# A change to a kernel

A Trainium2 kernel in raw Bass. Each change is traced through the code before it is run; then its result is given, and at the end why.

## The inputs

From the reference program:

~~~python
kernel_name = 'mk_recurrent_d1_jaxref_r8_f075e5'
~~~

The reference program's inputs, by name, type and shape:

~~~text
L0_attn_x: float32 [2, 1024, 128]
L0_attn_W_in: float32 [384, 128]
L0_attn_conv_w: float32 [192, 4]
L0_attn_conv_b: float32 [192]
L0_attn_W_gates: float32 [384, 192]
L0_attn_b_gates: float32 [384]
L0_attn_forget_base: float32 [192]
L0_attn_W_out: float32 [128, 192]
L0_ffn_Wqkv: float32 [6, 128, 3072]
L0_ffn_q_scale: float32 [6, 64]
L0_ffn_k_scale: float32 [6, 64]
L0_ffn_Wo: float32 [6, 1024, 128]
L0_ffn_ln_g: float32 [6, 128]
L0_ffn_ln_b: float32 [6, 128]
L0_ffn_W1: float32 [6, 128, 682]
L0_ffn_b1: float32 [6, 682]
L0_ffn_W2: float32 [6, 341, 128]
L0_ffn_b2: float32 [6, 128]
~~~

## The kernel

This version passes the check below. Parts that the changes do not touch are left out, as marked.

~~~python
import math
from contextlib import ExitStack
import numpy as np
import concourse.bass as bass
from concourse import mybir
F32 = mybir.dt.float32
I32 = mybir.dt.int32
ALU = mybir.AluOpType
ACT = mybir.ActivationFunctionType
AX = mybir.AxisListType
P = 128
B, SEQ, DIM = 2, 1024, 128
TILES = SEQ // P
HIDDEN, CONV_K = 192, 4
HID_LO, HID_HI = P, HIDDEN - P
DEPTH, HEADS, DH, WINDOW = 6, 16, 64, 32
INNER = HEADS * DH
HP = HEADS // 2
FF = int(DIM * 4 * 2 / 3)
FF_CHUNKS = [(c, min(P, FF - c)) for c in range(0, FF, P)]
QK_SCALE = 8.0
MASKED = -1e30
# ... lines 23 to 30 stand in the diff
def valid(step):
    return not isinstance(step, int) or 0 <= step < STEPS
def qn_order(i):
    order = []
# ... lines 35 to 48 stand in the diff
    for b in range(B):
        if valid(i - 2):
            order += [("probs", b, f) for f in range(2)]
        if valid(i - 1):
            order += [("qk", b, f) for f in range(4)]
    return order
def pv_order(i):
    order = []
# ... lines 57 to 63 stand in the diff
    if isinstance(i, int):
        n = sum(len(order(k)) for k in range(i)) + order(i).index(what)
        return n % 2, n // 2 + 1
    full = order(LOOP)
    n = sum(len(order(k)) for k in range(LOOP)) + full.index(what)
    return n % 2, (i - LOOP) * (len(full) // 2) + (n // 2 + 1)
def exists(order, i, what):
    return not isinstance(i, int) or (i >= 0 and what in order(i))
def build(nc, a):
    with ExitStack() as ctx:
        def sb(name, shape, dt=F32):
            return ctx.enter_context(nc.sbuf_tensor(name, shape, dt))
        def sem(name):
            return ctx.enter_context(nc.semaphore(name))
        x = sb("x", [P, B, 1 + SEQ])
        xmid = sb("xmid", [P, B, 1 + SEQ])
# ... lines 80 to 86 left out
def recurrent_branch(nc, a, x, branch, ident, eps_col, s_const):
    with ExitStack() as ctx:
        def sb(name, shape, dt=F32):
            return ctx.enter_context(nc.sbuf_tensor(name, shape, dt))
        def sem(name):
            return ctx.enter_context(nc.semaphore(name))
# ... lines 93 to 129 left out
        with nc.Block() as block:
# ... lines 131 to 239 left out
            def _(act):
# ... lines 241 to 257 left out
                for g in range(3):
                    s.activation(sig_in[:, g, :], ps[:, 2 * g:2 * g + 2, :].rearrange("p a b -> p (a b)"), ACT.Sigmoid,
                                 bias=par[:, g // 2, 6:7], scale=1.0).then_inc(s_i, 1)
# ... lines 261 to 272 left out
            def _(pe):
# ... lines 274 to 289 left out
                def from_y(c0):
                    for half in range(2):
                        cols = slice(half * COLS, (half + 1) * COLS)
# ... lines 293 to 309 left out
                for b in range(B):
                    hi = slice(HID_HI * b, HID_HI * (b + 1))
                    for half in range(2):
                        cols = slice(half * COLS, (half + 1) * COLS)
# ... lines 314 to 316 left out
def layers(nc, a, x, xmid, ident):
    with ExitStack() as ctx:
        def sb(name, shape, dt=F32):
            return ctx.enter_context(nc.sbuf_tensor(name, shape, dt))
        def sem(name):
            return ctx.enter_context(nc.semaphore(name))
        def per_stream(name, shape):
            return [sb(f"{name}{b}", shape) for b in range(B)]
        wqkv = sb("wqkv", [P, 3 * INNER])
# ... lines 326 to 332 stand in the diff
        first = sb("first", [P, TILES, WINDOW])
        centre_w = sb("centre_w", [P, P])
        mean_col = sb("mean_col", [P, 1])
        ones = sb("ones", [P, P])
        tab = sb("tab", [P, 4, DH])
        xs = per_stream("xs", [P, P])
        qk = per_stream("qk", [P, 2 * INNER])
# ... lines 340 to 350 left out
        pbd = sb("pbd", [P, HP, 2, 2, 2, WINDOW])
        oT = sb("oT", [P, HP, 2, 2 * WINDOW])
        fx, fc, fsq, fxn, diag = (sb(n, [P, B, P]) for n in ("fx", "fc", "fsq", "fxn", "diag"))
        hid = sb("hid", [P, len(FF_CHUNKS), B, P])
        ps_qn = [ctx.enter_context(nc.psum_tensor(f"ps_qn{i}", [P, COLS], F32)) for i in range(2)]
        ps_tr = [ctx.enter_context(nc.psum_tensor(f"ps_tr{i}", [P, COLS], F32)) for i in range(2)]
        ps_s = ctx.enter_context(nc.psum_tensor("ps_s", [P, HP, 2, 2 * WINDOW], F32))
        ps_pv = [ctx.enter_context(nc.psum_tensor(f"ps_pv{i}", [P, COLS], F32)) for i in range(2)]
        DOWN = slice(P, P + B * P)
# ... lines 360 to 366 stand in the diff
        def streams(name):
            return [sem(f"{name}{b}") for b in range(B)]
        tab_ready = sem("tab_ready")
        xs_ready, ss_sum, ss_ready, newton = map(streams, ("xs_ready", "ss_sum", "ss_ready", "newton"))
        rotated, added, qk_ready = map(streams, ("rotated", "added", "qk_ready"))
        v_carried, v_moved = map(streams, ("v_carried", "v_moved"))
        k_carried = streams("k_carried")
        s_full, s_read = sem("scores_filled"), sem("scores_read")
        max_ready, shifted, exp_ready, sum_ready, rec_ready, probs_ready = map(streams, (
            "max_ready", "shifted", "exp_ready", "sum_ready", "rec_ready", "probs_ready"))
        fx_ready, diag_ready, fxn_ready, gel_ready = map(sem, (
            "fx_ready", "diag_ready", "fxn_ready", "gelu_ready"))
        NEWTON = 11
        def layer_of(step):
            return step // TILES
        def cols(step, lead):
            return bass.ds((step % TILES) * P + lead, P)
        def at(step):
            return bass.ds(step % TILES, 1)
# ... lines 386 to 398 stand in the diff
                half(i, 1)
            with eng.Fori(LOOP, STEPS) as i:
                half(i, 0)
                half(i, 1)
            for i in range(STEPS, STEPS + DRAIN):
                half(i, 0)
                half(i, 1)
        with nc.Block() as block:
            @block.sync
            def _(sp):
                def load_wqkv(l, part):
                    c = slice(part * INNER, (part + 1) * INNER)
# ... lines 411 to 421 stand in the diff
                sp.dma_start(scales[:, :, :].rearrange("p l d -> p (l d)"), a["scales"].partition_broadcast(P)).then_inc(consts, 16)
# ... lines 423 to 429 stand in the diff
                        return
                    if isinstance(j, int) and j == 0:
                        sp.wait_ge(cleared, 1)
                    else:
                        wait_fill(sp, pv_full, pv_order, i, ("pv", b, 3))
                    sp.dma_start(v_back[b][0:WINDOW, :], v_own[b][P - WINDOW:P, :]).then_inc(v_carried[b], 16)
                    wait_fill(sp, qn_done, qn_order, j, ("qkv", b, 5))
                    sp.dma_start(v_back[b][WINDOW:P, :], v_new[b][0:P - WINDOW, :]).then_inc(v_moved[b], 16)
                    sp.wait_ge(v_carried[b], (j + 1) * 16)
                    sp.dma_start(v_own[b][:, :], v_new[b][:, :]).then_inc(v_moved[b], 16)
                def load_next_wqkv(l):
                    i = l * TILES + TILES - 1
                    wait_fill(sp, qn_full, qn_order, i, ("qkv", 1, 1))
                    load_wqkv(l + 1, 0)
                    move_v(i, 1)
                    wait_fill(sp, qn_full, qn_order, i, ("qkv", 1, 3))
                    load_wqkv(l + 1, 1)
                    wait_fill(sp, qn_full, qn_order, i, ("qkv", 1, 5))
# ... lines 448 to 478 stand in the diff
                def flat(t):
                    return t[:, :, :].rearrange("p b t -> p (b t)")
                def next_bank(i, what):
                    bank, n = fill(qn_order, i, what)
                    ring_free(pe, qn_done, bank, n)
                    return bank
                def qkv(i, b, chunks):
                    if not valid(i):
                        return
                    if 0 in chunks:
                        pe.wait_ge(xs_ready[b], i + 1)
                    pe.wait_ge(wqkv_in[chunks[0] // 2], (layer_of(i) + 1) * 16)
                    for c in chunks:
                        bank = next_bank(i, ("qkv", b, c))
                        mm(ps_qn[bank][:, :], xs[b][:, :], wqkv[:, c * COLS:(c + 1) * COLS],
                           start=True, stop=True).then_inc(qn_full[bank], 1)
                def transpose_probs(i, b):
                    j = i - 2
                    if not valid(j):
                        return
# ... lines 499 to 505 stand in the diff
                        last.then_inc(tr_full[bank], 1)
                def transpose_qk(i, b):
                    j = i - 1
                    if not valid(j):
                        return
                    for f in range(4):
# ... lines 512 to 518 stand in the diff
                        last.then_inc(tr_full[bank], 1)
                def scores(i, b):
                    j = i - 1
# ... lines 522 to 528 stand in the diff
                        wait_prev(pe, s_read, 2 * j, j)
                    for hp in range(HP):
                        for u in range(2):
                            for odd in range(2):
                                w = 2 * u + odd
                                last = mm(ps_s[64 * odd:64 * odd + 64, hp, u, :],
                                          qbd[:, hp, w, :, :].rearrange("p h q -> p (h q)"),
                                          kT[b][:, hp, WINDOW * w:WINDOW * (w + 2)], start=True, stop=True)
                    last.then_inc(s_full, 1)
                def probs_v(i, b):
                    j = i - 2
                    if not valid(j):
                        return
                    pe.wait_ge(v_moved[b], (j + 1) * 32)
# ... lines 543 to 549 stand in the diff
                            hp, odd = 2 * f + m // 2, m % 2
                            v = (v_own if odd else v_back)[b]
# ... lines 552 to 561 stand in the diff
                        pe.wait_ge(wo_in, (layer_of(j) + 1) * 16)
                        for f in (2, 3):
                            wait_fill(pe, pv_done, pv_order, i, ("pv", b, f))
# ... lines 565 to 583 stand in the diff
                        return
                    pe.wait_ge(fx_ready, n + 1)
                    bank = next_bank(i, "centre")
                    mm(ps_qn[bank][:, 0:B * P], centre_w[:, :], flat(fx), start=True, stop=True).then_inc(qn_full[bank], 1)
                def ffn_up(i, c):
                    m = i - 4
# ... lines 590 to 596 stand in the diff
                    mm(ps_qn[bank][0:w, 0:B * P], w1[:, r:r + w], flat(fxn), start=True, stop=True)
                    mm(ps_qn[bank][0:w, B * P:2 * B * P], w1[:, FF + r:FF + r + w], flat(fxn),
                       start=True, stop=True).then_inc(qn_full[bank], 1)
# ... lines 600 to 617 stand in the diff
            @block.scalar
            def _(act):
# ... lines 620 to 622 left out
                def evac_probs(i, b):
                    j = i - 2
                    if not valid(j):
                        return
                    pi, pb = before(i, b)
                    wait_fill(act, pv_full, pv_order, pi, ("pv", pb, 3))
# ... lines 629 to 639 stand in the diff
                    for c in chunks:
                        bank, n = fill(qn_order, i, ("qkv", b, c))
                        act.wait_ge(qn_full[bank], n)
                        if c < 4:
                            if c == 0:
                                wait_prev(act, added[b], i * 2, i)
                            f(qk[b][:, c * COLS:(c + 1) * COLS], ps_qn[bank][:, :], ACT.Copy)
                            if c == 0:
                                wait_prev(act, ss_sum[b], i, i)
                            f(sq[b][:, c * COLS:(c + 1) * COLS], ps_qn[bank][:, :], ACT.Square).then_inc(qn_done[bank], 1)
# ... lines 650 to 653 left out
                def evac_pv(i, b):
# ... lines 655 to 659 left out
                    for k in range(4):
                        bank, n = fill(pv_order, i, ("pv", b, k))
                        act.wait_ge(pv_full[bank], n)
                        for h in range(2):
                            rows = slice(DH * h, DH * (h + 1))
                            last = f(oT[rows, 2 * k:2 * k + 2, :, :].rearrange("p m a c -> p (m a) c"),
                                     ps_pv[bank][rows, :].rearrange("p (x h c) -> p x h c", h=2, c=DH)[:, :, h, :], ACT.Copy)
                        last.then_inc(pv_done[bank], 1)
                def evac_qk(i, b):
# ... lines 669 to 675 left out
                    for k in range(2):
                        bank, n = fill(tr_order, i, ("qk", b, k))
                        act.wait_ge(tr_full[bank], n)
                        for h in range(2):
# ... lines 680 to 692 stand in the diff
                    act.wait_ge(shifted[b], j + 1)
                    f(pr[b][:, :, :, :], pr[b][:, :, :, :], ACT.Exp, scale=QK_SCALE).then_inc(exp_ready[b], 1)
                def ffn_square(i):
# ... lines 696 to 698 left out
                    bank, k = fill(qn_order, i, "centre")
                    act.wait_ge(qn_full[bank], k)
                    if not (isinstance(n, int) and n == 0):
                        wait_fill(act, pv_done, pv_order, i - 1, ("out", 1))
                    f(fc[:, :, :].rearrange("p b t -> p (b t)"), ps_qn[bank][:, 0:B * P], ACT.Copy)
                    if not (isinstance(n, int) and n == 0):
                        wait_fill(act, pv_full, pv_order, i - 1, ("out", 0))
                    f(fsq[:, :, :].rearrange("p b t -> p (b t)"), ps_qn[bank][:, 0:B * P], ACT.Square).then_inc(qn_done[bank], 1)
                def ffn_gelu(i, c):
                    m = i - 4
                    if not valid(m):
                        return
# ... lines 711 to 736 stand in the diff
            def _(dve):
                v = nc.vector
                def shift_in(i, b):
                    if not valid(i):
                        return
                    if not (isinstance(i, int) and i == 0):
                        wait_fill(dve, qn_full, qn_order, i - 1, ("qkv", b, 5))
                    v.tensor_copy(xs[b][0:64, :], x[0:64, b, cols(i, 1)])
                    v.tensor_copy(xs[b][64:P, :], x[64:P, b, cols(i, 0)]).then_inc(xs_ready[b], 1)
# ... lines 746 to 759 left out
                def sine(s, b, k):
                    if not valid(s):
                        return
                    if b:
                        dve.wait_ge(added[0], 2 * s + k + 1)
                    elif not (isinstance(s, int) and s == 0):
                        dve.wait_ge(added[1], 2 * (s - 1) + k + 1)
                    dve.wait_ge(tab_ready, s + 1)
                    part = slice(k * INNER, (k + 1) * INNER)
                    swapped = qk[b][:, part].rearrange("p (h s d) -> p h s d", s=2, d=DH // 2)[:, :, ::-1, :]
                    v.tensor_tensor(t2[:, part].rearrange("p (h s d) -> p h s d", s=2, d=DH // 2), swapped,
                                    tab[:, 2 * k + 1:2 * k + 2, :].rearrange("p o (s d) -> p o s d", s=2)
                                    .broadcast_to([P, HEADS, 2, DH // 2]), ALU.mult).then_inc(rotated[b], 1)
                def cosine(s, b, k):
                    if not valid(s):
                        return
                    dve.wait_ge(rotated[b], 4 * s + 2 * k + 1)
                    src = qk[b][:, k * INNER:(k + 1) * INNER].rearrange("p (h d) -> p h d", d=DH)
                    v.tensor_tensor(src, src, tab[:, 2 * k:2 * k + 1, :].broadcast_to([P, HEADS, DH]),
                                    ALU.mult).then_inc(rotated[b], 1)
# ... lines 780 to 811 left out
                def masked(j, b):
# ... lines 813 to 816 left out
                    flat = pr[b][:, :, :, :].rearrange("p m u k -> p m (u k)")
                    v.tensor_tensor(flat, ps_s[:, :, :, :].rearrange("p m u k -> p m (u k)"),
                                    mask[:, at(j), :].broadcast_to([P, HP, P]), ALU.add).then_inc(s_read, 1)
                def maxima(j, b):
                    if not valid(j):
                        return
                    dve.wait_ge(s_read, 2 * j + b + 1)
                    v.tensor_reduce(rmax[b][:, :], pr[b][:, :, :, :].rearrange("p m u k -> p (m u) k"), AX.X,
                                    ALU.max).then_inc(max_ready[b], 1)
                def less_max(j, b):
                    if not valid(j):
                        return
                    dve.wait_ge(max_ready[b], j + 1)
                    rows = pr[b][:, :, :, :].rearrange("p m u k -> p (m u) k")
                    v.tensor_tensor(rows, rows, rmax[b][:, :].unsqueeze(2).broadcast_to([P, 2 * HP, 2 * WINDOW]),
                                    ALU.subtract).then_inc(shifted[b], 1)
                def row_sums(j, b):
                    if not valid(j):
                        return
                    dve.wait_ge(exp_ready[b], j + 1)
                    v.tensor_reduce(rsum[b][:, :], pr[b][:, :, :, :].rearrange("p m u k -> p (m u) k"), AX.X,
                                    ALU.add).then_inc(sum_ready[b], 1)
                def row_recips(j, b):
                    if not valid(j):
                        return
# ... lines 842 to 847 stand in the diff
                                           x[:, b, cols(j, 1)].rearrange("p (u a q) -> p a u q", u=2, a=2), ALU.add)
# ... lines 849 to 855 stand in the diff
                        if not (isinstance(n, int) and n == 0):
                            dve.wait_ge(newton[0], NEWTON * i)
                        last = v.tensor_scalar(ss[0][:, 2 * HEADS:], ps_pv[bank][:, VAR:VAR + B], LN_EPS, None, ALU.add)
# ... lines 859 to 867 stand in the diff
                        return
                    j, m = i - 3, i - 4
                    bank, k = fill(pv_order, i - 1, ("out", 1))
                    dve.wait_ge(pv_full[bank], k)
                    if valid(j):
                        last = residual(bank, j, 1)
                    if valid(m):
                        wait_fill(dve, qn_full, qn_order, i - 1, ("up", 2))
                        last = v.tensor_tensor(fxn[:, :, :].rearrange("p b t -> p (b t)"),
                                               fc[:, :, :].rearrange("p b t -> p (b t)"), ps_pv[bank][:, DOWN], ALU.mult)
# ... lines 878 to 885 stand in the diff
                    if not valid(n):
                        return
                    for b in range(B):
                        wait_fill(dve, pv_done, pv_order, i - 1, ("out", b))
                    if not (isinstance(n, int) and n == 0):
                        wait_fill(dve, qn_full, qn_order, i - 1, "centre")
                    v.tensor_copy(fx[0:64, :, :], xmid[0:64, :, cols(n, 1)])
                    v.tensor_copy(fx[64:P, :, :], xmid[64:P, :, cols(n, 0)]).then_inc(fx_ready, 1)
                def ffn_diag(i):
# ... lines 895 to 898 left out
                    if not (isinstance(n, int) and n == 0):
                        wait_fill(dve, pv_full, pv_order, i - 1, ("out", 1))
                    for s in range(B):
                        last = v.tensor_scalar(diag[:, s, :], ident[:, :], rinv[0][:, 2 * HEADS + s:2 * HEADS + s + 1], None,
                                               ALU.mult)
                    last.then_inc(diag_ready, 1)
                def ffn_gate(i, c):
                    m = i - 4
                    if not valid(m):
                        return
                    w = FF_CHUNKS[c][1]
# ... lines 910 to 916 stand in the diff
                        for k in ks:
# ... lines 918 to 978 stand in the diff
                    else:
# ... lines 980 to 996 left out
            def _(pool):
# ... lines 998 to 1005 left out
                def add(s, b, k):
                    if not valid(s):
                        return
                    wait_fill(pool, tr_full, tr_order, s, ("qk", b, 2))
                    wait_fill(pool, tr_full, tr_order, s, ("qk", b, 3))
                    pool.wait_ge(rotated[b], 4 * s + 2 * k + 2)
                    part = slice(k * INNER, (k + 1) * INNER)
                    g.tensor_tensor(qkr[b][:, part], qk[b][:, part], t2[:, part], ALU.add).then_inc(added[b], 1)
                def scale(s, b, k):
# ... lines 1015 to 1022 left out
                def scale_probs(j, b):
# ... lines 1024 to 1026 left out
                    rows = pr[b][:, :, :, :].rearrange("p m u k -> p (m u) k")
                    g.tensor_tensor(rows, rows, rrec[b][:, :].unsqueeze(2).broadcast_to([P, 2 * HP, 2 * WINDOW]),
                                    ALU.mult).then_inc(probs_ready[b], 1)
                def half(i, b):
                    s, j, other = (i, i - 1, 0) if b else (i - 1, i - 2, 1)
# ... lines 1032 to 1039 stand in the diff
                steps(pool, half)
def combine(nc, a, x, branch, ident):
    with ExitStack() as ctx:
        def sem(name):
            return ctx.enter_context(nc.semaphore(name))
        NT = B * TILES
# ... lines 1046 to 1049 left out
        xin_in, sig_ready, silu_ready, prod_ready, tr_full, sum_ready, out_sent = map(sem, (
# ... lines 1051 to 1085 left out
def rotary_constants():
# ... lines 1087 to 1093 left out
    scale = np.power(base[None, :], power[:, None]).astype(f)
# ... lines 1095 to 1125 left out
    small = np.zeros((DEPTH, P, SMALL), np.float32)
    small[:, :, SM_G], small[:, :, SM_B], small[:, :, SM_B2] = np.asarray(L0_ffn_ln_g), np.asarray(L0_ffn_ln_b), np.asarray(L0_ffn_b2)
    b1 = np.asarray(L0_ffn_b1)
# ... lines 1129 to 1145 left out
~~~

## The check

Each version is built for the chip and then run in the instruction-level simulator with its race detector on. The run must end, and the outputs must be finite and agree with the reference within bounds. A version can fail by a data race, a semaphore race, a deadlock, NaN or inf, wrong values, a read of memory that it has not written, or a refusal by the build. The simulator fills memory that was never written with NaN and refuses most reads of bytes that still belong to an earlier tile.

## Change 1, to the kernel above

~~~diff
--- before.py
+++ after.py
@@ -23,8 +23,8 @@
 LN_EPS = 1e-5
 NORM_FLOOR_SQ = 1e-24
 STEPS = DEPTH * TILES
-LOOP = 5
-DRAIN = 4
+LOOP = 6
+DRAIN = 5
 COLS = 512
 SM_G, SM_B, SM_B2, SM_VAL, SM_GATE = 0, 1, 2, 3, 6
 SMALL = 9
@@ -35,14 +35,16 @@
     for b in range(B):
         if valid(i):
             order += [("qkv", b, 0), ("qkv", b, 1)]
-        if b == 0 and valid(i - 4):
-            order += [("up", 0), ("up", 1)]
         if b == 0 and valid(i - 3):
             order += ["centre"]
-        if b == 0 and valid(i - 4):
+        if valid(i):
+            order += [("qkv", b, 2), ("qkv", b, 3)]
+        if b == 1 and valid(i - 4):
+            order += [("up", 0), ("up", 1)]
+        if valid(i):
+            order += [("qkv", b, 4), ("qkv", b, 5)]
+        if b == 1 and valid(i - 4):
             order += [("up", 2)]
-        if valid(i):
-            order += [("qkv", b, c) for c in range(2, 6)]
     return order
 def tr_order(i):
     order = []
@@ -57,7 +59,7 @@
     for b in range(B):
         if valid(i - 2):
             order += [("pv", b, f) for f in range(4)]
-        if valid(i - 2) or valid(i - 3) or (b == 0 and valid(i - 4)):
+        if valid(i - 2) or valid(i - 3) or (b == 0 and valid(i - 5)):
             order += [("out", b)]
     return order
 def fill(order, i, what):
@@ -326,7 +328,9 @@
         wo = sb("wo", [P, HP, DIM])
         w1 = sb("w1", [P, 2 * FF])
         w2 = sb("w2", [P, len(FF_CHUNKS), DIM])
-        small = sb("small", [P, SMALL])
+        ln_gb = sb("ln_gb", [P, SM_B2])
+        b2 = sb("b2", [P, 1])
+        b1 = sb("b1", [P, SMALL - SM_VAL])
         rot = sb("rot", [P, TILES, 4 * DH])
         scales = sb("scales", [P, DEPTH, 4 * DH])
         mask = sb("mask", [P, TILES, P])
@@ -360,7 +364,7 @@
         VAR = P + B * P
         consts, cleared, centre_ready = sem("consts_loaded"), sem("cleared"), sem("centre_w_ready")
         wqkv_in = [sem(f"w{n}_loaded") for n in "qkv"]
-        wo_in, ffn_in = sem("wo_loaded"), sem("ffn_loaded")
+        wo_in, gb_in, w1_in, w2_in, b2_in = map(sem, ("wo_loaded", "ln_gb_loaded", "w1_loaded", "w2_loaded", "b2_loaded"))
         qn_full, qn_done = [[sem(f"qn_{n}{i}") for i in range(2)] for n in ("filled", "evacuated")]
         tr_full, tr_done = [[sem(f"tr_{n}{i}") for i in range(2)] for n in ("filled", "evacuated")]
         pv_full, pv_done = [[sem(f"pv_{n}{i}") for i in range(2)] for n in ("filled", "evacuated")]
@@ -386,13 +390,13 @@
         def wait_prev(eng, semaphore, value, step):
             if not (isinstance(step, int) and step == 0):
                 eng.wait_ge(semaphore, value)
-        def wait_fill(eng, sems, order, i, what):
+        def wait_fill(eng, sems, order, i, what, per=1):
             if exists(order, i, what):
                 bank, n = fill(order, i, what)
-                eng.wait_ge(sems[bank], n)
-        def ring_free(eng, done, bank, count):
+                eng.wait_ge(sems[bank], n * per)
+        def ring_free(eng, done, bank, count, per=1):
             if not (isinstance(count, int) and count == 1):
-                eng.wait_ge(done[bank], count - 1)
+                eng.wait_ge(done[bank], (count - 1) * per)
         def steps(eng, half):
             for i in range(LOOP):
                 half(i, 0)
@@ -411,11 +415,17 @@
                     sp.dma_start(wqkv[:, c], a["Wqkv"][l, :, c]).then_inc(wqkv_in[part], 16)
                 def load_wo(l):
                     sp.dma_start(wo[:, :, :], a["Wo"][l, :, :].rearrange("(c p) n -> p c n", p=P)).then_inc(wo_in, 16)
-                def load_ffn(l):
-                    sp.dma_start(w1[:, :], a["W1"][l, :, :]).then_inc(ffn_in, 16)
-                    sp.dma_start(w2[:, 0:2, :], a["W2"][l, 0:2 * P, :].rearrange("(c p) n -> p c n", p=P)).then_inc(ffn_in, 16)
-                    sp.dma_start(w2[0:FF - 2 * P, 2, :], a["W2"][l, 2 * P:FF, :]).then_inc(ffn_in, 16)
-                    sp.dma_start(small[:, :], a["small"][l, :, :]).then_inc(ffn_in, 16)
+                def load_gb(l):
+                    sp.dma_start(ln_gb[:, :], a["small"][l, :, 0:SM_B2]).then_inc(gb_in, 16)
+                def load_w1(l):
+                    sp.dma_start(w1[:, :], a["W1"][l, :, :]).then_inc(w1_in, 16)
+                def load_b1(l):
+                    sp.dma_start(b1[:, :], a["small"][l, :, SM_VAL:SMALL]).then_inc(w1_in, 16)
+                def load_w2(l):
+                    sp.dma_start(w2[:, 0:2, :], a["W2"][l, 0:2 * P, :].rearrange("(c p) n -> p c n", p=P)).then_inc(w2_in, 16)
+                    sp.dma_start(w2[0:FF - 2 * P, 2, :], a["W2"][l, 2 * P:FF, :]).then_inc(w2_in, 16)
+                def load_b2(l):
+                    sp.dma_start(b2[:, :], a["small"][l, :, SM_B2:SM_VAL]).then_inc(b2_in, 16)
                 for part in range(3):
                     load_wqkv(0, part)
                 sp.dma_start(rot[:, :, :], a["rot"]).then_inc(consts, 16)
@@ -423,7 +433,11 @@
                 sp.dma_start(mask[:, :, :], a["mask"]).then_inc(consts, 16)
                 sp.dma_start(first[:, :, :], a["first"]).then_inc(consts, 16)
                 load_wo(0)
-                load_ffn(0)
+                load_gb(0)
+                load_w1(0)
+                load_b1(0)
+                load_w2(0)
+                load_b2(0)
                 def move_v(i, b):
                     j = i - 1
                     if not valid(j):
@@ -448,31 +462,46 @@
                     load_wqkv(l + 1, 2)
                 for l in range(DEPTH + 1):
                     i = l * TILES
+                    again = 0 < l < DEPTH
                     for b in range(B):
                         move_v(i, b)
                     for b in range(B):
                         move_v(i + 1, b)
-                    if 0 < l < DEPTH:
+                    if again:
                         wait_fill(sp, pv_full, pv_order, i + 1, ("out", 1))
                         load_wo(l)
-                    if l < DEPTH:
-                        for b in range(B):
-                            move_v(i + 2, b)
-                        move_v(i + 3, 0)
-                        if l > 0:
-                            wait_fill(sp, pv_done, pv_order, i + 3, ("out", 0))
-                            load_ffn(l)
-                        move_v(i + 3, 1)
-                        for b in range(B):
-                            move_v(i + 4, b)
+                    for b in range(B):
+                        move_v(i + 2, b)
+                    if again:
+                        sp.wait_ge(fxn_ready, i)
+                        load_gb(l)
+                    for b in range(B):
+                        move_v(i + 3, b)
+                    if again:
+                        wait_fill(sp, qn_full, qn_order, i + 3, ("up", 2))
+                        load_w1(l)
+                        wait_fill(sp, qn_done, qn_order, i + 3, ("up", 2))
+                        load_b1(l)
+                    move_v(i + 4, 0)
+                    if again:
+                        wait_fill(sp, pv_full, pv_order, i + 4, ("out", 0))
+                        load_w2(l)
+                        wait_fill(sp, pv_done, pv_order, i + 4, ("out", 0))
+                        load_b2(l)
+                    move_v(i + 4, 1)
+                    if l == 0:
+                        for t in range(5, TILES - 1):
+                            for b in range(B):
+                                move_v(t, b)
+                    elif l < DEPTH:
                         with sp.Fori(5, TILES - 1) as t:
                             for b in range(B):
                                 move_v(i + t, b)
-                        move_v(i + TILES - 1, 0)
-                        if l < DEPTH - 1:
-                            load_next_wqkv(l)
-                        else:
-                            move_v(i + TILES - 1, 1)
+                    move_v(i + TILES - 1, 0)
+                    if l < DEPTH - 1:
+                        load_next_wqkv(l)
+                    else:
+                        move_v(i + TILES - 1, 1)
             @block.tensor
             def _(pe):
                 mm, tr = nc.tensor.matmul, nc.tensor.transpose
@@ -499,7 +528,7 @@
                     pe.wait_ge(probs_ready[b], j + 1)
                     for f in range(2):
                         bank, n = fill(tr_order, i, ("probs", b, f))
-                        ring_free(pe, tr_done, bank, n)
+                        ring_free(pe, tr_done, bank, n, 2)
                         for m in range(4):
                             last = tr(ps_tr[bank][:, m * P:(m + 1) * P],
                                       pr[b][:, 4 * f + m, :, :].rearrange("p u k -> p (u k)"), ident[:, :])
@@ -512,7 +541,7 @@
                         if f % 2 == 0:
                             pe.wait_ge(qk_ready[b], 2 * j + f // 2 + 1)
                         bank, n = fill(tr_order, i, ("qk", b, f))
-                        ring_free(pe, tr_done, bank, n)
+                        ring_free(pe, tr_done, bank, n, 2)
                         for m in range(4):
                             last = tr(ps_tr[bank][:, m * P:(m + 1) * P], qkr[b][:, (4 * f + m) * P:(4 * f + m + 1) * P],
                                       ident[:, :])
@@ -522,7 +551,7 @@
                     if not valid(j):
                         return
                     for f in (2, 3):
-                        wait_fill(pe, tr_done, tr_order, i, ("qk", b, f))
+                        wait_fill(pe, tr_done, tr_order, i, ("qk", b, f), 2)
                     if b:
                         pe.wait_ge(s_read, 2 * j + 1)
                     else:
@@ -543,7 +572,7 @@
                     pe.wait_ge(v_carried[b], (j + 1) * 16)
                     for f in range(4):
                         if f % 2 == 0:
-                            wait_fill(pe, tr_done, tr_order, i, ("probs", b, f // 2))
+                            wait_fill(pe, tr_done, tr_order, i, ("probs", b, f // 2), 2)
                         bank, n = fill(pv_order, i, ("pv", b, f))
                         ring_free(pe, pv_done, bank, n)
                         for m in range(4):
@@ -552,10 +581,10 @@
                             last = mm(ps_pv[bank][:, m * P:(m + 1) * P], v[:, hp * P:(hp + 1) * P],
                                       pbd[:, hp, odd, :, :, :].rearrange("p h u q -> p (h u q)"), start=True, stop=True)
                         last.then_inc(pv_full[bank], 1)
-                def out_fill(i, b):
+                def out_projection(i, b):
                     if not exists(pv_order, i, ("out", b)):
                         return
-                    j, n, m = i - 2, i - 3, i - 4
+                    j, n, m = i - 2, i - 3, i - 5
                     bank, k = fill(pv_order, i, ("out", b))
                     ring_free(pe, pv_done, bank, k)
                     if valid(j):
@@ -565,19 +594,25 @@
                         for hp in range(HP):
                             last = mm(ps_pv[bank][:, 0:P], wo[:, hp, :], oT[:, hp, :, :].rearrange("p a c -> p (a c)"),
                                       start=(hp == 0), stop=(hp == HP - 1))
+                    if b == 0 and valid(m):
+                        pe.wait_ge(w2_in, (layer_of(m) + 1) * 32)
+                        wait_fill(pe, qn_done, qn_order, i - 1, ("up", 2))
+                        for c, (r, w) in enumerate(FF_CHUNKS):
+                            last = mm(ps_pv[bank][:, DOWN], w2[0:w, c, :], hid[0:w, c, :, :].rearrange("p b t -> p (b t)"),
+                                      start=(c == 0), stop=(c == len(FF_CHUNKS) - 1))
                     if b == 0 and valid(n):
                         wait_fill(pe, qn_done, qn_order, i, "centre")
                         for s in range(B):
                             last = mm(ps_pv[bank][:, VAR + s:VAR + s + 1], fsq[:, s, :], mean_col[:, :], start=True, stop=True)
-                    if b == 0 and valid(m):
-                        wait_fill(pe, qn_done, qn_order, i, ("up", 2))
-                        for c, (r, w) in enumerate(FF_CHUNKS):
-                            last = mm(ps_pv[bank][:, DOWN], w2[0:w, c, :], hid[0:w, c, :, :].rearrange("p b t -> p (b t)"),
-                                      start=(c == 0), stop=(c == len(FF_CHUNKS) - 1))
-                    if b == 1 and valid(n):
-                        pe.wait_ge(diag_ready, n + 1)
-                        last = mm(ps_pv[bank][:, DOWN], ones[:, :], flat(diag), start=True, stop=True)
-                    last.then_inc(pv_full[bank], 1)
+                    if b == 0 or not valid(n):
+                        last.then_inc(pv_full[bank], 1)
+                def ffn_broadcast(i):
+                    n = i - 3
+                    if not valid(n):
+                        return
+                    bank, k = fill(pv_order, i, ("out", 1))
+                    pe.wait_ge(diag_ready, n + 1)
+                    mm(ps_pv[bank][:, DOWN], ones[:, :], flat(diag), start=True, stop=True).then_inc(pv_full[bank], 1)
                 def ffn_centre(i):
                     n = i - 3
                     if not valid(n):
@@ -590,7 +625,7 @@
                     if not valid(m):
                         return
                     if c == 0:
-                        pe.wait_ge(ffn_in, (layer_of(m) + 1) * 64)
+                        pe.wait_ge(w1_in, (layer_of(m) + 1) * 32)
                         pe.wait_ge(fxn_ready, m + 1)
                     r, w = FF_CHUNKS[c]
                     bank = next_bank(i, ("up", c))
@@ -600,18 +635,20 @@
                 def half(i, b):
                     transpose_probs(i, b)
                     qkv(i, b, (0, 1))
-                    if b == 0:
-                        ffn_up(i, 0)
                     probs_v(i, b)
                     if b == 0:
+                        ffn_centre(i)
+                    qkv(i, b, (2, 3))
+                    transpose_qk(i, b)
+                    if b == 1:
+                        ffn_up(i, 0)
                         ffn_up(i, 1)
-                        ffn_centre(i)
-                        ffn_up(i, 2)
-                    transpose_qk(i, b)
-                    qkv(i, b, (2, 3))
+                    out_projection(i, b)
                     scores(i, b)
                     qkv(i, b, (4, 5))
-                    out_fill(i, b)
+                    if b == 1:
+                        ffn_up(i, 2)
+                        ffn_broadcast(i)
                 pe.wait_ge(cleared, 1)
                 pe.wait_ge(centre_ready, 1)
                 steps(pe, half)
@@ -629,11 +666,8 @@
                     for k in range(2):
                         bank, n = fill(tr_order, i, ("probs", b, k))
                         act.wait_ge(tr_full[bank], n)
-                        for u in range(2):
-                            rows = slice(DH * u, DH * (u + 1))
-                            last = f(pbd[rows, 4 * k:4 * k + 4, :, :, u, :].rearrange("p m a h q -> p (m a h) q"),
-                                     ps_tr[bank][rows, :].rearrange("p (x q) -> p x q", q=WINDOW), ACT.Copy)
-                        last.then_inc(tr_done[bank], 1)
+                        f(pbd[0:DH, 4 * k:4 * k + 4, :, :, 0, :].rearrange("p m a h q -> p (m a h) q"),
+                          ps_tr[bank][0:DH, :].rearrange("p (x q) -> p x q", q=WINDOW), ACT.Copy).then_inc(tr_done[bank], 1)
                 def evac_qkv(i, b, chunks):
                     if not valid(i):
                         return
@@ -680,13 +714,13 @@
                             rows = slice(DH * h, DH * (h + 1))
                             last = f(qbd[rows, 4 * k:4 * k + 4, :, h, :],
                                      ps_tr[bank][rows, :].rearrange("p (m w q) -> p m w q", m=4, w=4), ACT.Copy)
-                        last.then_inc(tr_done[bank], 1)
+                        last.then_inc(tr_done[bank], 2)
                     act.wait_ge(k_carried[b], j + 1)
                     for k in range(2):
                         bank, n = fill(tr_order, i, ("qk", b, 2 + k))
                         act.wait_ge(tr_full[bank], n)
                         f(kT[b][:, 4 * k:4 * k + 4, WINDOW:],
-                          ps_tr[bank][:, :].rearrange("p (m t) -> p m t", m=4), ACT.Copy).then_inc(tr_done[bank], 1)
+                          ps_tr[bank][:, :].rearrange("p (m t) -> p m t", m=4), ACT.Copy).then_inc(tr_done[bank], 2)
                 def exps(j, b):
                     if not valid(j):
                         return
@@ -711,26 +745,28 @@
                     bank, k = fill(qn_order, i, ("up", c))
                     act.wait_ge(qn_full[bank], k)
                     if c == 0 and not (isinstance(m, int) and m == 0):
-                        wait_fill(act, pv_full, pv_order, i - 1, ("out", 0))
+                        wait_fill(act, pv_full, pv_order, i, ("out", 0))
                     w = FF_CHUNKS[c][1]
                     f(hid[0:w, c, :, :].rearrange("p b t -> p (b t)"), ps_qn[bank][0:w, B * P:2 * B * P], ACT.Gelu,
-                      bias=small[0:w, SM_GATE + c:SM_GATE + c + 1], scale=1.0).then_inc(gel_ready, 1)
+                      bias=b1[0:w, len(FF_CHUNKS) + c:len(FF_CHUNKS) + c + 1], scale=1.0).then_inc(gel_ready, 1)
                 def half(i, b):
                     evac_probs(i, b)
                     evac_qkv(i, b, (0, 1))
-                    if b == 0:
-                        ffn_gelu(i, 0)
                     evac_pv(i, b)
                     if b == 0:
-                        ffn_gelu(i, 1)
                         ffn_square(i)
-                        ffn_gelu(i, 2)
+                    evac_qkv(i, b, (2, 3))
+                    if b == 0:
                         exps(i - 2, 1)
                     else:
                         exps(i - 1, 0)
                     evac_qk(i, b)
-                    evac_qkv(i, b, (2, 3))
+                    if b == 1:
+                        ffn_gelu(i, 0)
+                        ffn_gelu(i, 1)
                     evac_qkv(i, b, (4, 5))
+                    if b == 1:
+                        ffn_gelu(i, 2)
                 act.wait_ge(cleared, 1)
                 steps(act, half)
             @block.vector
@@ -842,6 +878,16 @@
                     dve.wait_ge(sum_ready[b], j + 1)
                     wait_prev(dve, probs_ready[b], j, j)
                     v.reciprocal(rrec[b][:, :], rsum[b][:, :]).then_inc(rec_ready[b], 1)
+                def evac_probs(i, b):
+                    j = i - 2
+                    if not valid(j):
+                        return
+                    wait_fill(dve, pv_full, pv_order, *((i, ("pv", 0, 3)) if b else (i - 1, ("pv", 1, 3))))
+                    for k in range(2):
+                        bank, n = fill(tr_order, i, ("probs", b, k))
+                        dve.wait_ge(tr_full[bank], n)
+                        v.tensor_copy(pbd[DH:P, 4 * k:4 * k + 4, :, :, 1, :].rearrange("p m a h q -> p (m a h) q"),
+                                      ps_tr[bank][DH:P, :].rearrange("p (x q) -> p x q", q=WINDOW)).then_inc(tr_done[bank], 1)
                 def residual(bank, j, b):
                     return v.tensor_tensor(xmid[:, b, cols(j, 1)].rearrange("p (u a q) -> p a u q", u=2, a=2),
                                            ps_pv[bank][:, 0:P].rearrange("p (a u q) -> p a u q", u=2, a=2),
@@ -849,7 +895,7 @@
                 def take_out0(i):
                     if not exists(pv_order, i, ("out", 0)):
                         return
-                    j, n, m = i - 2, i - 3, i - 4
+                    j, n, m = i - 2, i - 3, i - 5
                     bank, k = fill(pv_order, i, ("out", 0))
                     dve.wait_ge(pv_full[bank], k)
                     if valid(n):
@@ -859,9 +905,10 @@
                     if valid(j):
                         last = residual(bank, j, 0)
                     if valid(m):
+                        dve.wait_ge(b2_in, (layer_of(m) + 1) * 16)
                         last = v.scalar_tensor_tensor(x[:, :, cols(m, 1)],
                                                       ps_pv[bank][:, DOWN].rearrange("p (b t) -> p b t", b=B),
-                                                      small[:, SM_B2:SM_B2 + 1], xmid[:, :, cols(m, 1)], ALU.add, ALU.add)
+                                                      b2[:, :], xmid[:, :, cols(m, 1)], ALU.add, ALU.add)
                     last.then_inc(pv_done[bank], 1)
                 def take_out1(i):
                     if not exists(pv_order, i - 1, ("out", 1)):
@@ -878,8 +925,8 @@
                     last.then_inc(pv_done[bank], 1)
                     if valid(m):
                         dve.wait_ge(pv_done[bank], k)
-                        dve.wait_ge(ffn_in, (layer_of(m) + 1) * 64)
-                        v.tensor_scalar(fxn[:, :, :], fxn[:, :, :], small[:, SM_G:SM_G + 1], small[:, SM_B:SM_B + 1],
+                        dve.wait_ge(gb_in, (layer_of(m) + 1) * 16)
+                        v.tensor_scalar(fxn[:, :, :], fxn[:, :, :], ln_gb[:, SM_G:SM_G + 1], ln_gb[:, SM_B:SM_B + 1],
                                         ALU.mult, ALU.add).then_inc(fxn_ready, 1)
                 def ffn_shift(i):
                     n = i - 3
@@ -910,7 +957,7 @@
                     bank, k = fill(qn_order, i, ("up", c))
                     dve.wait_ge(gel_ready, 3 * m + c + 1)
                     gel = hid[0:w, c, :, :].rearrange("p b t -> p (b t)")
-                    v.scalar_tensor_tensor(gel, ps_qn[bank][0:w, 0:B * P], small[0:w, SM_VAL + c:SM_VAL + c + 1], gel,
+                    v.scalar_tensor_tensor(gel, ps_qn[bank][0:w, 0:B * P], b1[0:w, c:c + 1], gel,
                                            ALU.add, ALU.mult).then_inc(qn_done[bank], 1)
                 def half0(i):
                     def root(*ks):
@@ -918,61 +965,55 @@
                             inverse_root(i - 1, 1, None, k)
                     s, j = i - 1, i - 2
                     take_out1(i)
+                    evac_probs(i, 0)
                     carry_k(i, 0)
                     masked(j, 1)
                     ffn_shift(i)
+                    sine(s, 1, 0)
                     maxima(j, 1)
+                    cosine(s, 1, 0)
+                    less_max(j, 1)
                     square_sums(s, 1)
-                    less_max(j, 1)
+                    sine(s, 1, 1)
                     floor(s, 1)
-                    ffn_gate(i, 0)
+                    cosine(s, 1, 1)
                     root(0)
-                    sine(s, 1, 0)
+                    row_sums(j, 1)
                     root(1)
-                    cosine(s, 1, 0)
+                    row_recips(j, 1)
                     root(2)
-                    ffn_gate(i, 1)
-                    root(3)
-                    ffn_gate(i, 2)
-                    root(4)
-                    row_sums(j, 1)
-                    root(5)
-                    row_recips(j, 1)
-                    root(6)
-                    sine(s, 1, 1)
-                    root(7)
-                    cosine(s, 1, 1)
-                    root(8)
                     shift_in(i, 1)
-                    root(9, 10)
+                    root(*range(3, NEWTON))
                 def half1(i):
                     def root(*ks):
                         for k in ks:
                             inverse_root(i, 0, i - 3, k)
                     s, j = i, i - 1
                     take_out0(i)
+                    evac_probs(i, 1)
                     carry_k(i, 1)
                     masked(j, 0)
+                    sine(s, 0, 0)
+                    maxima(j, 0)
+                    cosine(s, 0, 0)
+                    less_max(j, 0)
                     square_sums(s, 0)
-                    maxima(j, 0)
+                    sine(s, 0, 1)
                     floor(s, 0)
-                    less_max(j, 0)
+                    cosine(s, 0, 1)
                     root(0)
-                    sine(s, 0, 0)
+                    row_sums(j, 0)
                     root(1)
-                    cosine(s, 0, 0)
+                    row_recips(j, 0)
                     root(2)
-                    row_sums(j, 0)
+                    shift_in(i + 1, 0)
                     root(3)
-                    row_recips(j, 0)
+                    ffn_gate(i, 0)
                     root(4)
-                    sine(s, 0, 1)
-                    root(5)
-                    cosine(s, 0, 1)
-                    root(6, 7)
-                    shift_in(i + 1, 0)
-                    root(8, 9, 10)
+                    ffn_gate(i, 1)
+                    root(*range(5, NEWTON))
                     ffn_diag(i)
+                    ffn_gate(i, 2)
                 def half(i, b):
                     if b:
                         half1(i)
@@ -1032,8 +1073,8 @@
                     if b:
                         tables(i)
                     add(s, other, 0)
+                    add(s, other, 1)
                     scale_probs(j, other)
-                    add(s, other, 1)
                     scale(s, other, 0)
                     scale(s, other, 1)
                 pool.wait_ge(consts, 64)
~~~

### Trace

1. The diff, in order.
- `LOOP = 6`, `DRAIN = 5`: unrolled head and tail.
- `qn_order`, `pv_order`: ps_qn order moves the up fills to b == 1; the down projection moves to step m+5.
- `small` splits into `ln_gb`, `b2`, `b1`; `ffn_in` splits into `gb_in`, `w1_in`, `w2_in`, `b2_in`.
- `wait_fill` and `ring_free` take `per`; `tr_done` counts 2 per fill.
- SP: new load functions and places; layer 0 moves unrolled.
- PE: `out_projection`, `ffn_broadcast`, new half order.
- ACT: `evac_probs` does rows 0:64 of ps_tr; new gelu places; `evac_qk` increments by 2.
- DVE: new `evac_probs` for rows 64:128 into pbd, new operands, reordered half0 and half1.
- Pool: `add(s, other, 1)` before `scale_probs`.

2. Ring arithmetic. qn per full step: b0 has q0 q1 centre q2..q5 (7), b1 has q0..q3 up0 up1 q4 q5 up2 (9), total 16, even. Lengths for steps 0..5 are 12, 12, 12, 13, 16, 16, so LOOP starts at 81. pv is 10 per full step, first full at step 5 because of `valid(i - 5)`. With LOOP = 6, a symbolic i-1 at i = 6 means step 5, which is full in both orders, so the offset formula holds. The tail is steps 48..52; m = 47 reaches out0 at i = 52. Closed.

3. PE issue order against `qn_order`. half0: q0 q1, centre, q2 q3, q4 q5. half1: q0 q1, q2 q3, up0, up1, q4 q5, up2. Both agree. Index 13 (q4) waits for gate 0 of index 11, index 14 for gate 1, index 15 for q4. DVE half1 reaches gates 0 and 1 before `ffn_diag`; ACT runs gelu 0 and 1 before `evac_qkv(i, b, (4, 5))`. PE issues up2 before the diag wait in `ffn_broadcast`. No cycle.

4. `tr_done` with two engines. A probs fill gets 1 from ACT and 1 from DVE, a qk fill gets 2 from ACT. Fill n waits for `(count - 1) * per` = 2(n-1), and only n-1 fills can have incremented by then, so neither half alone satisfies it. The probs_v and scores waits use 2n before a later fill of the bank is issued. Closed by `ring_free(pe, tr_done, bank, n, 2)`.

5. Can ACT and DVE collide in one ps_tr bank? ACT reads partitions 0:64, DVE 64:128, so quadrants 0-1 against 2-3. The Trainium skill's PSUM page measures different quadrants of one bank as clean. pbd merges m, a, h at stride 64 into 16 rows of 32, matching `"p (x q) -> p x q"`. WAR on pbd is held by the DVE wait on the preceding half's `("pv", ., 3)`. Closed.

6. Parameter loads, l = 1, i = 8. gb: `sp.wait_ge(fxn_ready, i)` means tokens 0..7 are through, at step 11. w1: after up2 of step 11 is filled, the last use by layer 0; b1 after up2's gate. `w1_in` needs 32 per layer from two DMAs, both required. w2: after out0 of step 12 (m = 7); b2 after its evacuation. Readers wait on the matching totals. b1 is read by ACT and DVE behind PE's `w1_in` wait. Slices: SM_VAL = 3, so b1 has 6 columns, values 0..2 and gates 3..5; b2 is column 2. Closed.

7. Does SP stall a needed move? Before the fxn wait SP has issued moves through step i+2; fxn of i-1 needs PE through half1(i+2). Before the up2 wait both moves of i+3 are issued. Before out0 of i+4, only move (i+4, 0) is issued, and PE puts out_projection ahead of q4 q5 in half0. Nothing printed closes a cycle.

8. out banks. out0 runs wo, DOWN, VAR as closed groups on disjoint columns; a later start clears bits, not data. The out1 increment comes from `ffn_broadcast` when n is valid, otherwise from `last`; i = 50 takes the first path without touching `last`. hid: `wait_fill(act, pv_full, pv_order, i, ("out", 0))` follows the read of m = i-5. Closed.

9. DVE reorder. Before, half1 ran `square_sums(s, 0)` ahead of `sine(s, 0, 0)`. Now `sine(s, 0, 0)` follows `masked(j, 0)`, with `square_sums` four places later. Who orders the read of qk[0] after ACT's write? The write is `f(qk[b][:, c * COLS:(c + 1) * COLS], ps_qn[bank][:, :], ACT.Copy)`. sine is printed whole: its waits are `added` (for t2) and `dve.wait_ge(tab_ready, s + 1)`. Neither names qn_done.

10. Middle trip, i = 10: `masked(9, 0)` must follow scores(10, 0), which waits for tr_done of qk(10, 0, 3), evacuated by ACT after `evac_qkv(10, 0, ...)`. So qk[0] is written. take_out0 gives the same order through evac_pv. For b = 1, half0(10) has masked(8, 1) behind scores(9, 1), after ACT's evacuation of (9, 1). Steady state is ordered.

11. First trip, half1(0): take_out0(0) returns as no out exists; evac_probs returns as j = -2; masked has j = -1, as do maxima and less_max. carry_k's body is left out; ACT's `k_carried[b], j + 1` ties it to j = i-1 = -1. Then sine(0, 0, 0): b = 0 and s = 0, so no added wait; only tab_ready >= 1, from Pool's tables. The tables body is left out, but its product comes from rot and scales. DVE's earlier shift_in(0, .) only increments xs_ready. No printed wait puts this read of qk[0][:, 0:1024] after ACT's copies of chunks 0 and 1. The wait that used to cover it must have come with `square_sums`, whose lines are left out.

12. The other stream, half0(1): take_out1(1) and masked(-1, 1) do nothing; sine(0, 1, 0) waits `added[0]` >= 1, which comes from rotated[0], not from qk[1]. shift_in(1, 0) waited for q5 of b = 0 only. So qk[1] is also read without an order after ACT's step 0 copies. The k = 1 sines still follow square_sums.

13. Could this be a hang or NaN instead? tab_ready does arrive, so no hang. If sine runs early it reads unwritten qk, but the missing order itself exists on every schedule. cosine also writes the same bytes in place against ACT's copy.

14. Pool's swap: add waits `rotated[b]` 4s+2k+2, produced by the cosines; in DVE half0 and half1 both cosines stand before row_sums, so the earlier add meets its count without depending on scale_probs. Closed.

15. Weighing: rings, loads and bank quadrants hold. The step 0 sines lost the order that square_sums gave them, while masked covers only later steps. Forecast: a data race on qk between ACT's copy and DVE's sine. The remaining doubt is an unseen wait in tables or carry_k.

Verdict before the run: it fails with a data race (chance of passing: 14 in 100).

### Result

The version was refused by the build.

~~~text
ValueError: Your last dimension for in_small ap.ap=[[9, 128]] isn't contiguous! This results in O(n) DMAs for 1 element each. Fix or silence with `dma_start(..., allow_slow_non_contiguous=True)` or `with nc.allow_non_contiguous_dma(reason=...)`, which add [1, 1] padding
  line 87, in build: layers(nc, a, x, xmid, ident)
  line 411, in layers: @block.sync
  line 440, in _: load_b2(0)
  line 428, in load_b2: sp.dma_start(b2[:, :], a["small"][l, :, SM_B2:SM_VAL]).then_inc(b2_in, 16)
~~~

## Trying a fix

The message shows the DRAM side of one load, `in_small`, as `[[9, 128]]`: 128 elements, nine apart. `small` has rows of SMALL = 9, and SM_B2:SM_VAL is 2:3, so the slice is one column wide and its unit dimension is gone. No contiguous last dimension remains, and every element becomes its own DMA run. The change set this off by replacing the whole-row load of `small` with `load_b2`; line 428 is the load, line 440 its first call. Step 6 checked which column this was, not its layout. The repair here is to give each row a contiguous run. `load_gb` (two columns) and `load_b1` (six) were accepted before it, so loading columns 2 and 3 into a two-column `b2`, and reading only column 0, keeps the separate load and semaphore. No other new load is one column wide.

~~~diff
--- before.py
+++ after.py
@@ -330,5 +330,5 @@
         w2 = sb("w2", [P, len(FF_CHUNKS), DIM])
         ln_gb = sb("ln_gb", [P, SM_B2])
-        b2 = sb("b2", [P, 1])
+        b2 = sb("b2", [P, 2])
         b1 = sb("b1", [P, SMALL - SM_VAL])
         rot = sb("rot", [P, TILES, 4 * DH])
@@ -426,5 +426,5 @@
                     sp.dma_start(w2[0:FF - 2 * P, 2, :], a["W2"][l, 2 * P:FF, :]).then_inc(w2_in, 16)
                 def load_b2(l):
-                    sp.dma_start(b2[:, :], a["small"][l, :, SM_B2:SM_VAL]).then_inc(b2_in, 16)
+                    sp.dma_start(b2[:, :], a["small"][l, :, SM_B2:SM_B2 + 2]).then_inc(b2_in, 16)
                 for part in range(3):
                     load_wqkv(0, part)
@@ -909,5 +909,5 @@
                         last = v.scalar_tensor_tensor(x[:, :, cols(m, 1)],
                                                       ps_pv[bank][:, DOWN].rearrange("p (b t) -> p b t", b=B),
-                                                      b2[:, :], xmid[:, :, cols(m, 1)], ALU.add, ALU.add)
+                                                      b2[:, 0:1], xmid[:, :, cols(m, 1)], ALU.add, ALU.add)
                     last.then_inc(pv_done[bank], 1)
                 def take_out1(i):
~~~

The load now has the two-column row form that `load_gb` already passed with, and `b2[:, 0:1]` is still column 2 of `small`. The semaphore count stays 16 per layer; the tile grows by four bytes per partition. The build should get past this line. The larger risk is the hidden fault of steps 11 and 12: at step 0 `sine` has no printed wait on ACT's copies into `qk`, so a race is the likely next result. Chance of passing: 17 in 100.

The patched version read memory that it had not written, or went out of bounds.

~~~text
RuntimeError: Attempt to read data for sbuf tensor qk0 (id: 57) accessed memory that's potentially conflicting with
  - alpha (line 92, 
~~~

### A second try, on top of the first

The run shows that the first fault is gone: the build passes, and one it hid appears. The message, cut after "(line 92,", says a read of `qk0`, id 57, met memory still tied to `alpha`, likely an earlier tensor in the same space. This fits steps 11 and 12: in `half1(0)`, `sine(0, 0, 0)` passes with `tab_ready` alone, while ACT may not have copied chunks 0 and 1 into `qk[0]`. The change set it off by moving `sine(s, 0, 0)` ahead of `square_sums(s, 0)`, and likewise `sine(s, 1, 0)`. The repair must order each sine after its copies. Waiting in `sine` on `qn_done` of chunks 2k and 2k+1 covers both streams and both halves and keeps the new order. Each counted Square follows its Copy on ACT.

~~~diff
--- before.py
+++ after.py
@@ -802,4 +802,6 @@
                         dve.wait_ge(added[1], 2 * (s - 1) + k + 1)
                     dve.wait_ge(tab_ready, s + 1)
+                    for c in (2 * k, 2 * k + 1):
+                        wait_fill(dve, qn_done, qn_order, s, ("qkv", b, c))
                     part = slice(k * INNER, (k + 1) * INNER)
                     swapped = qk[b][:, part].rearrange("p (h s d) -> p h s d", s=2, d=DH // 2)[:, :, ::-1, :]
~~~

INNER is 1024 and COLS 512, so half k is exactly chunks 2k and 2k+1. ACT evacuates them in the half before the sine, from fills that need nothing later from DVE, so no cycle appears. Symbolic `s = i - 1` at i = 6 falls on step 5, already full, so counts hold. The ring orders later increments after the counted ones. What remains is a third fault in rows left out, such as `tables` or `masked`. Chance of passing: 69 in 100.

The patched version passed the check.

The pass confirms that the two patches together satisfy the check; the patched version was not run on a chip. They cure both faults for the check. The two-column load was shown alone to clear the build; the `k = 1` and second-stream waits were not tested alone, and the `k = 1` ones may add order that `square_sums`, left out, already gave. The second try rests on left-out lines: the bodies of `square_sums`, `tables` and `carry_k` are not printed, and the shown part of the message names `qk0` but not the instruction that read it.

## Why change 1 failed

The rule is the builder's own: in raw Bass, a DMA whose last dimension is not contiguous is refused unless explicitly allowed. The Trainium skill's DMA page gives the cost behind it, one descriptor per element. Before the change the whole-row load of `small` kept a unit step in the last dimension.

The run after that repair stopped at a read of `qk0`, and the wait added to `sine` ended that second fault. A reader on another engine has to be ordered behind the write by semaphore waits, directly or through a chain of waits over other engines. DVE's program order carries such a wait only to what stands behind it, so an instruction moved in front of the waiting one loses it. Before the change `square_sums` stood ahead of each first sine and likely carried that order; its body is left out. In later steps `masked` supplies it by the trace's reading, since its own wait is left out too; ahead of the step 0 sines it returns early. A sine there could read `qk` before ACT filled it, and the simulator refuses such a read.

On a chip. The build refuses this version, so no program exists and nothing reaches a chip.

The trace in hindsight. Step 6 went wrong. It closed after checking the places of the loads, the semaphore totals and the slice bounds, and so took any slice of `small` for a legal DMA source. Step 1 listed the new loads, but no step wrote out their access patterns.

Steps 9 to 12 named a real second fault, which the first run after the build fits: the moved `sine` reads `qk[0]` too early at step 0. The `qn_done` wait in `sine` ended it in the patched version. Step 15 repeated that the loads hold and wrongly ranked this fault first, since the build comes before any run. Step 13 named the read of unwritten `qk`, which is the form that the run reported, while the forecast named a data race.

Step 2 slipped without effect on the result. `pv_order` already lists ten entries from step 2 on, because `valid(i - 2)` alone admits both outs, and `valid(i - 5)` changes the list only in the tail.

To carry over. When a change splits one DMA into loads of column slices, write out each slice's access pattern: a one-column slice of a wider DRAM row leaves the row pitch as the last step, and in raw Bass this builder refuses it unless explicitly allowed. When a change moves an instruction ahead of another, ask which wait it stood behind, and check the first step, where guarded neighbours do nothing.
